# A change to a kernel

A Trainium2 kernel in Tile for eight cores. Each change is traced through the code before it is run; then its result is given, and at the end why.

## The inputs

From the reference program:

~~~python
kernel_name = 'mk_seq_preln_d1_jaxref_r4_ef8656'
~~~

The reference program's inputs, by name, type and shape, before any split over the cores:

~~~text
L0_attn_hidden_states: bfloat16 [1, 2048, 512]
L0_attn_in_proj_w: bfloat16 [512, 2576]
L0_attn_conv_w: bfloat16 [1536, 4]
L0_attn_conv_b: bfloat16 [1536]
L0_attn_dt_bias: bfloat16 [16]
L0_attn_A_log: bfloat16 [16]
L0_attn_D: bfloat16 [16]
L0_attn_norm_w: bfloat16 [1024]
L0_attn_out_proj_w: bfloat16 [1024, 512]
L0_attn_ln1_w: bfloat16 [512]
L0_attn_ln2_w: bfloat16 [512]
L0_attn_gate_w: bfloat16 [512, 2048]
L0_attn_up_w: bfloat16 [512, 2048]
L0_attn_down_w: bfloat16 [2048, 512]
L0_ffn_Wr: bfloat16 [512, 8]
L0_ffn_Wg: bfloat16 [8, 512, 352]
L0_ffn_Wu: bfloat16 [8, 512, 352]
L0_ffn_Wd: bfloat16 [8, 352, 512]
~~~

## The kernel

This version passes the check below. Parts that the changes do not touch are left out, as marked.

~~~python
from contextlib import ExitStack
import numpy as np
import ml_dtypes
import concourse.bass as bass
import concourse.tile as tile
from concourse import mybir
from concourse.kernels.custom_comms.operand import DstId, remote_transfer
from concourse.libnrt import (
    PhysicalAddress,
    get_dma_mask_from_physical,
    logical_to_physical_core_id,
)
BF = mybir.dt.bfloat16
F32 = mybir.dt.float32
U32 = mybir.dt.uint32
AF = mybir.ActivationFunctionType
OP = mybir.AluOpType
AX = mybir.AxisListType
P = 128
NCORE = 8
GROUPS = [list(range(8))]
T = 256
D = 512
H = 16
EPS = 1e-5
NSLOT = 56
PAD = 64
A = "L0_attn_"
def input_shard_spec():
    return {}
def bc(ap, axis, n):
    ap = ap.unsqueeze(axis)
    shape = list(ap.shape)
    shape[axis] = n
    return ap.to_broadcast(shape)
def to_first(arm):
    rank = arm.logical % NCORE
    def route(r):
        src = logical_to_physical_core_id(arm.logical - rank + r, arm.node_id_4, trn_type="TRN2")
        dst = logical_to_physical_core_id(arm.logical - rank, arm.node_id_4, trn_type="TRN2")
        return dst, get_dma_mask_from_physical(src, dst)
    dst, mask = route(rank)
    total = sum(bin(route(r)[1]).count("1") for r in range(NCORE))
    return rank, dst, mask, total
def kernel(tc, ins, outs):
    nc = tc.nc
    out = outs[0]
    bf16 = ml_dtypes.bfloat16
    ident_np = np.eye(P).astype(bf16)
    tri_np = np.triu(np.ones((P, P), np.float32))
    mneg_np = np.where(np.tril(np.ones((P, P)), -1) > 0, -1e30, 0.0).astype(bf16)
    swap_np = np.roll(np.eye(P), 64, axis=1).astype(bf16)
    sel48_np = np.zeros((P, H), np.float32)
    selc_np = np.zeros((2, 64, 4, 2, 64), np.float32)
    for h in range(H):
        b, i = h // 4, h // 2 % 2
        selc_np[b % 2, 3 * H + h, b // 2 * 2 + i, h % 2, :] = 1.0
        for s in range(3):
            sel48_np[s * H + h, h] = sel48_np[64 + s * H + h, h] = 1.0
    selc_np = selc_np.reshape(P, 512).astype(bf16)
    const_np = np.concatenate(
        [ident_np, tri_np.view(bf16), mneg_np, swap_np, sel48_np.astype(bf16)], axis=1)
    NC_ = const_np.shape[1]
    const2_np = np.concatenate(
        [np.triu(np.ones((P, P))).astype(bf16),
         np.tile(np.arange(1, 129, dtype=np.float32), (P, 1)).view(bf16)], axis=1)
    core_np = np.zeros((NCORE, 24), np.float32)
    for r in range(NCORE):
        core_np[r, :r] = 1.0
        core_np[r, 8] = 1.0 if r > 0 else 0.0
        core_np[r, 16:24] = np.arange(8)
    const_d = nc.inline_tensor(const_np, name="c_const")
    selc_d = nc.inline_tensor(selc_np, name="c_selc")
    const2_d = nc.inline_tensor(const2_np, name="c_const2")
    core_d = nc.inline_tensor(core_np.astype(bf16), name="c_core")
    with (
        tc.tile_pool(name="wts", bufs=1) as wp,
        tc.tile_pool(name="const", bufs=1) as cp,
        tc.tile_pool(name="act", bufs=1) as ap_,
        tc.tile_pool(name="wk", bufs=2) as wk,
        tc.tile_pool(name="ps", bufs=8, space=bass.MemoryType.PSUM) as pp,
        ExitStack() as ordered,
    ):
        def bank(dt=F32):
            n = 512 if dt == F32 else 1024
            return pp.tile([P, n], dt, name="bank", tag="bank")
        ET = mybir.EngineType
        ordered.enter_context(tc.manual_schedule(engines={ET.PE, ET.DVE, ET.Activation, ET.Pool, ET.SP}))
        pid = nc.sync.partition_id()
        x = ins[A + "hidden_states"][0]
        xt = cp.tile([P, 2, D], BF, name="xt")
        xh = cp.tile([3, D], BF, name="xh")
        rows = cp.tile([1, 72], BF, name="rows")
        const = cp.tile([P, NC_], BF, name="const")
        vrow = cp.tile([16, P], BF, name="vrow")
        vrow2 = cp.tile([12, P], BF, name="vrow2")
        flag = cp.tile([3, 1], BF, name="flag")
        wrow = cp.tile([12, 512], BF, name="wrow")
        selc = cp.tile([P, 512], BF, name="selc")
        ident = const[:, 0:128]
        tri = const[:, 128:384].bitcast(F32)
        mneg = const[:, 384:512]
        swap = const[:, 512:640]
        sel48 = const[:, 640:656]
        nc.scalar.dma_start(out=const[:], in_=const_d[:, :])
        nc.sync.dma_start(
            out=xt[:], in_=x[bass.ds(pid * T, T), :].rearrange("(c p) d -> p c d", p=P))
        nc.sync.dma_start(out=xh[:], in_=x[bass.ds(((pid + 7) % 8) * T + T - 3, 3), :])
        nc.gpsimd.dma_start(out=wrow[:], in_=ins[A + "conv_w"].rearrange("(t p) k -> t (p k)", p=P))
        nc.gpsimd.dma_start(out=vrow[0:4, :], in_=ins[A + "ln1_w"].rearrange("(k p) -> k p", p=P))
        nc.gpsimd.dma_start(out=vrow[4:16, :], in_=ins[A + "conv_b"].rearrange("(t p) -> t p", p=P))
        nc.scalar.dma_start(out=rows[:, 0:16], in_=ins[A + "dt_bias"][:].unsqueeze(0))
        nc.scalar.dma_start(out=rows[:, 16:32], in_=ins[A + "A_log"][:].unsqueeze(0))
        nc.gpsimd.dma_start(out=rows[:, 32:48], in_=ins[A + "D"][:].unsqueeze(0))
        pid_a = nc.scalar.partition_id()
        nc.scalar.dma_start(out=rows[:, 48:72], in_=core_d[bass.ds(pid_a, 1), :])
        nc.scalar.dma_start(out=flag[:], in_=core_d[bass.ds(pid_a, 1), 8:9].to_broadcast([3, 1]))
        win_d = ins[A + "in_proj_w"].rearrange("(k p) n -> p k n", p=P)
        w_in = wp.tile([P, 4, 1552], BF, name="w_in", tag="WA")
        w_z = wp.tile([P, 4, 1024], BF, name="w_z", tag="WB")
# ... lines 121 to 126 left out
        const2 = cp.tile([P, 384], BF, name="const2")
# ... lines 128 to 130 left out
        wo = wp.tile([P, 8, D], BF, name="wo")
        nc.sync.dma_start(out=wo[:], in_=ins[A + "out_proj_w"].rearrange("(k p) n -> p k n", p=P))
        wgate = wp.tile([P, 4, 2048], BF, name="wgate", tag="WG")
        wup = wp.tile([P, 4, 2048], BF, name="wup", tag="WU")
        gd = ins[A + "gate_w"].rearrange("(k p) n -> p k n", p=P)
        ud = ins[A + "up_w"].rearrange("(k p) n -> p k n", p=P)
        def load_ffn(q):
            s = slice(q * 1024, (q + 1) * 1024)
            nc.sync.dma_start(out=wgate[:, :, s], in_=gd[:, :, s])
            nc.sync.dma_start(out=wup[:, :, s], in_=ud[:, :, s])
        load_ffn(0)
        wdown = wp.tile([P, 16, D], BF, name="wdown")
        wr = cp.tile([P, 4, 8], BF, name="wr")
        st = cp.tile([P, 3, 6], F32, name="st")
        mv = cp.tile([P, 3, 2], F32, name="mv")
        mhalf = cp.tile([P, 3], F32, name="mhalf")
        sc1 = cp.tile([P, 3, 3], F32, name="sc1")
        ones_r = cp.tile([1, P], BF, name="ones_r")
        ones_f = cp.tile([P, P], F32, name="ones_f")
        ones_b = cp.tile([P, 1], BF, name="ones_b")
        warm = cp.tile([P, 4], F32, name="warm")
        nc.gpsimd.memset(mhalf[:], -0.5)
        nc.gpsimd.memset(warm[:], 1.0)
        nc.gpsimd.tensor_tensor(out=warm[:, 1:2], in0=warm[:, 0:1], in1=mhalf[:, 0:1], op=OP.pow)
        nc.scalar.activation(out=warm[:, 2:3], in_=warm[:, 0:1], func=AF.Exp)
        nc.gpsimd.memset(ones_f[:], 1.0)
        nc.gpsimd.memset(ones_b[:], 1.0)
        nc.vector.memset(ones_r[:], 1.0)
        lm = cp.tile([P, 16, 8], F32, name="lm")
        nc.vector.memset(lm[:], 0.0)
        suf = cp.tile([P, 3, 16, 8], F32, name="suf")
        nc.vector.memset(suf[:], 0.0)
        def stats(sl, src):
            nc.vector.bn_stats(out=st[sl], in_=src)
        d3 = cp.tile([P, 2, 2, 4, H], BF, name="d3")
        r1 = cp.tile([P, 2, H], F32, name="r1")
        r2 = cp.tile([P, 2, H], F32, name="r2")
        wz = cp.tile([P, 512], BF, name="wz")
# ... lines 169 to 173 left out
        nc.vector.tensor_scalar(out=sc1[:, 0:2, 0], in0=mv[:, 0:2, 1], scalar1=1.0 + EPS,
                                scalar2=EPS * EPS, op0=OP.mult, op1=OP.add)
        nc.gpsimd.tensor_tensor(out=sc1[:, 0:2, 0], in0=sc1[:, 0:2, 0], in1=mhalf[:, 0:2], op=OP.pow)
        nc.vector.bn_stats(out=st[0:3, 2], in_=xh[:])
        nc.vector.bn_aggr(out=mv[0:3, 2], in_=st[0:3, 2])
        nc.vector.tensor_scalar(out=sc1[0:3, 2, 0:1], in0=mv[0:3, 2, 1:2], scalar1=1.0 + EPS,
                                scalar2=EPS * EPS, op0=OP.mult, op1=OP.add)
        nc.gpsimd.tensor_tensor(out=sc1[0:3, 2, 0:1], in0=sc1[0:3, 2, 0:1], in1=mhalf[0:3, 0:1], op=OP.pow)
        nc.vector.tensor_scalar(out=sc1[:, 0:2, 1], in0=mv[:, 0:2, 1], scalar1=EPS, scalar2=None, op0=OP.add)
        nc.gpsimd.tensor_tensor(out=sc1[:, 0:2, 1], in0=sc1[:, 0:2, 1], in1=mhalf[:, 0:2], op=OP.pow)
        wbank = bank()
        def warm_pe(n):
            for _ in range(n):
                nc.tensor.matmul(wbank[:], lhsT=wz[:, 0:P], rhs=wz[:], start=True, stop=True, skip_group_check=True)
        warm_pe(8)
        ptv_ = bank(BF)
        nc.tensor.transpose(out=ptv_[:, 0:16], in_=vrow[:], identity=ident[0:16, 0:16])
        for k in range(4):
            nc.tensor.transpose(out=ptv_[:, 16 + 12 * k:28 + 12 * k],
                                in_=wrow[:].rearrange("t (p k) -> t k p", k=4)[:, k], identity=ident[0:12, 0:12])
        vT = cp.tile([P, 64], F32, name="vT")
        nc.scalar.copy(out=vT[:], in_=ptv_[:, 0:64])
        ln1, cbf = vT[:, 0:4], vT[:, 4:16]
        cw = vT[:, 16:64].rearrange("p (k t) -> p k t", k=4)
        diag = ap_.tile([P, 12, 4, P], BF, name="diag", tag="bigA")
        warm_pe(8)
        ht = cp.tile([P, 2, D], BF, name="ht")
        hh = cp.tile([3, D], BF, name="hh")
        xn = cp.tile([P, 2, D], F32, name="xn")
        hT = cp.tile([P, 4, 259], BF, name="hT")
# ... lines 204 to 211 left out
        def halo():
            for k in range(4):
                nc.tensor.transpose(out=pthv[:, k, 0:3], in_=hh[:, k * P:(k + 1) * P], identity=ident[0:3, 0:3])
            nc.vector.tensor_tensor(out=hT[:, :, 0:3], in0=pthv[:, :, 0:3], in1=bc(ln1, 2, 3), op=OP.mult)
# ... lines 216 to 226 left out
        bcr = cp.tile([P, 72], F32, name="bcr")
        nc.scalar.copy(out=bcr[:], in_=prow[:, 0:72])
        dtb, alog, dsk = bcr[:, 0:16], bcr[:, 16:32], bcr[:, 32:48]
        coret, iota = bcr[:, 48:64], bcr[:, 64:72]
        ea = cp.tile([P, H], F32, name="ea")
        nc.scalar.activation(out=ea[:], in_=alog, func=AF.Exp)
        recv = ap_.tile([P, 8, 528], BF, name="recv", tag="RA")
        exchange = ExitStack()
        cc = exchange.enter_context(tc.collective(replica_groups=GROUPS, shared_outs=[recv[:]], sems=1))
        def build_diag(eng, t):
            eng.tensor_tensor(out=diag[:, t], in0=bc(ident, 1, 4), in1=bc(cw[:, :, t], 2, P), op=OP.mult)
        for t in range(9):
            build_diag(nc.gpsimd, t)
        def begin(t):
            ps = bank()
            for k in (0, 1):
                nc.tensor.matmul(ps[:, 0:259], lhsT=w_in[:, k, t * P:(t + 1) * P], rhs=hT[:, k, :],
                                 start=(k == 0), stop=False)
            return ps
# ... lines 246 to 251 left out
        dt = cp.tile([P, 2, H], F32, name="dt")
        s_ = [cp.tile([P, 2, H], F32, name=f"sp{i}") for i in range(6)]
        xr, au, u, w1, ln_, dd = s_
        nc.vector.tensor_tensor(out=xr[:], in0=pdt[:, 0:32].rearrange("p (c h) -> p c h", c=2),
                                in1=bc(dtb, 1, 2), op=OP.add)
        nc.vector.scalar_tensor_tensor(out=au[:], in0=xr[:], scalar=-1.0, in1=xr[:], op0=OP.mult, op1=OP.min)
        nc.scalar.activation(out=u[:], in_=au[:], func=AF.Exp)
        nc.vector.tensor_scalar(out=w1[:], in0=u[:], scalar1=2.0, scalar2=None, op0=OP.add)
        nc.vector.reciprocal(out=w1[:], in_=w1[:])
# ... lines 261 to 267 left out
        dA = cp.tile([P, 2, H], F32, name="dA")
        nc.vector.scalar_tensor_tensor(out=dA[:], in0=dt[:], scalar=-1.0, in1=bc(ea[:], 1, 2),
                                       op0=OP.mult, op1=OP.mult)
        nc.vector.scalar_tensor_tensor(out=sc1[:, 0:2, 2], in0=mv[:, 0:2, 0], scalar=-1.0, in1=sc1[:, 0:2, 1],
# ... lines 272 to 274 left out
        pre = ap_.tile([P, 12, 259], BF, name="pre", tag="Q0")
        cact = ap_.tile([P, 12, T], BF, name="cact", tag="Q1")
        conv_dve = ()
        def in_proj(t):
            ps = begun.pop(t) if t in begun else begin(t)
            for k in (2, 3):
                nc.tensor.matmul(ps[:, 0:259], lhsT=w_in[:, k, t * P:(t + 1) * P], rhs=hT[:, k, :],
                                 start=False, stop=(k == 3))
            if t not in (6, 7):
                nc.scalar.copy(out=pre[:, t], in_=ps[:, 0:259])
            else:
                nc.vector.tensor_copy(out=pre[:, t], in_=ps[:, 0:259])
        def conv_act(t, pcv):
            nc.scalar.activation(out=cact[:, t], in_=pcv[:, 0:T], func=AF.Silu, bias=cbf[:, t:t + 1])
        def conv(t):
            if t in conv_dve:
                acc = wk.tile([P, T], F32, name="acc", tag="bk", bufs=7)
                nc.vector.tensor_scalar(out=acc[:], in0=pre[:, t, 0:T], scalar1=cw[:, 0, t:t + 1], scalar2=None,
                                        op0=OP.mult)
                for k in range(1, 4):
                    nc.vector.scalar_tensor_tensor(out=acc[:], in0=pre[:, t, k:k + T], scalar=cw[:, k, t:t + 1],
                                                   in1=acc[:], op0=OP.mult, op1=OP.add)
                conv_act(t, acc)
                return
            pcv = bank()
            for k in range(4):
                nc.tensor.matmul(pcv[:, 0:T], lhsT=diag[:, t, k, :], rhs=pre[:, t, k:k + T],
                                 start=(k == 0), stop=(k == 3))
            conv_act(t, pcv)
# ... lines 304 to 313 left out
        dA2 = dA[:].rearrange("p c h -> p (c h)")
        nc.tensor.matmul(pc[:, 0:32], lhsT=tri, rhs=dA2, start=True, stop=True)
        nc.tensor.matmul(pc[:, 32:64], lhsT=ones_f[:], rhs=dA2, start=True, stop=True)
        dac = cp.tile([P, 2, H], F32, name="dac")
        tot = cp.tile([P, 2, H], F32, name="tot")
        nc.vector.tensor_copy(out=dac[:].rearrange("p c h -> p (c h)"), in_=pc[:, 0:32])
        nc.vector.tensor_copy(out=tot[:].rearrange("p c h -> p (c h)"), in_=pc[:, 32:64])
        dif = cp.tile([P, 48], F32, name="dif")
        dsc = cp.tile([P, 48], F32, name="dsc")
        totc = dif[:, 32:48].rearrange("p (c t) -> p c t", c=2)
        nc.vector.tensor_tensor(out=dif[:, 0:32].rearrange("p (c h) -> p c h", c=2), in0=tot[:], in1=dac[:],
                                op=OP.subtract)
        for hf in range(2):
            rs_ = slice(hf * 64, (hf + 1) * 64)
            nc.vector.tensor_copy(
                out=totc[rs_], in_=tot[rs_].rearrange("p c (t f) -> p c t f", f=2)[:, :, :, hf])
        nc.vector.tensor_copy(out=d3[:, :, 0, 0], in_=dac[:])
        nc.vector.tensor_tensor(out=r1[:], in0=dac[:], in1=d3[:, :, 0, 0], op=OP.subtract)
        nc.scalar.activation(out=dsc[:], in_=dif[:], func=AF.Exp)
        nc.scalar.activation(out=d3[:, :, 0, 3], in_=dac[:], func=AF.Exp)
        ds = dsc[:, 0:32].rearrange("p (c h) -> p c h", c=2)
        cdec = dsc[:, 32:48].rearrange("p (c t) -> p c t", c=2)
        dtd = cp.tile([P, 2, H], BF, name="dtd")
        in_proj(5)
        xb_tok = ap_.tile([P, 2, 512], BF, name="xb_tok")
        for c in range(2):
            pt = bank(BF)
            for t in range(4):
                nc.tensor.transpose(out=pt[:, t * P:(t + 1) * P], in_=cact[:, t, c * P:(c + 1) * P],
                                    identity=ident)
            nc.vector.tensor_copy(out=xb_tok[:, c], in_=pt[:, 0:512])
        nc.vector.tensor_tensor(out=dtd[:], in0=ds, in1=dt[:], op=OP.mult)
        def heads(tile_, c):
            return tile_[:, c].rearrange("p (g j n) -> p g j n", g=4, j=4)
        def per_head(s, c):
            return bc(s[:, c].rearrange("p (g j) -> p g j", g=4), 3, 64)
        xdtd = ap_.tile([P, 2, 1024], BF, name="xdtd", tag="Q2")
        xdt = ap_.tile([P, 2, 1024], BF, name="xdt", tag="Q3")
        xD = ap_.tile([P, 2, 1024], BF, name="xD", tag="Q4")
        xvs = [bc(xb_tok[:, c, 0:256].rearrange("p (g n) -> p g n", g=4), 2, 4) for c in range(2)]
        for eng, c, gs in ((nc.gpsimd, 1, slice(0, 3)), (nc.vector, 0, slice(0, 4)), (nc.vector, 1, slice(3, 4))):
            eng.tensor_tensor(out=heads(xdtd, c)[:, gs], in0=xvs[c][:, gs], in1=per_head(dtd, c)[:, gs], op=OP.mult)
        def skip(c):
            nc.gpsimd.tensor_tensor(out=heads(xD, c), in0=xvs[c],
                                    in1=bc(dsk.rearrange("p (g j) -> p g j", g=4), 3, 64), op=OP.mult)
        skip(0)
        conv(4)
        in_proj(6)
        conv(5)
        in_proj(7)
        nc.vector.tensor_copy(out=d3[:, :, 0, 1], in_=r1[:])
        nc.vector.tensor_tensor(out=r2[:], in0=r1[:], in1=d3[:, :, 0, 1], op=OP.subtract)
        nc.vector.tensor_copy(out=d3[:, :, 0, 2], in_=r2[:])
        nc.vector.tensor_copy(out=d3[:, :, 1], in_=d3[:, :, 0])
        pst = []
        for c in range(2):
            ps = bank()
            for g in range(4):
                for hf in range(2):
                    nc.tensor.matmul(
                        ps[hf * 64:(hf + 1) * 64, g * P:(g + 1) * P].rearrange("p (a n) -> p a n", a=2),
                        lhsT=xb_tok[:, c, 256 + g * 64:256 + (g + 1) * 64],
                        rhs=xdtd[:, c, g * 256:(g + 1) * 256].rearrange("p (a f n) -> p a f n", a=2, f=2)[:, :, hf],
                        start=True, stop=True, skip_group_check=True)
            pst.append(ps)
        stA = ap_.tile([P, 8, 64], F32, name="stA", tag="ST")
        send = ap_.tile([P, 528], BF, name="send")
        nc.scalar.copy(out=stA[:].rearrange("p k n -> p (k n)"), in_=pst[0][:])
        stmp = ap_.tile([P, 8, 64], F32, name="stmp", tag="SB")
        nc.vector.tensor_tensor(out=stmp[:], in0=pst[0][:].rearrange("p (k n) -> p k n", k=8),
                                in1=bc(cdec[:, 1], 2, 64), op=OP.mult)
        nc.vector.tensor_tensor(out=send[:, 0:512].rearrange("p (n k) -> p k n", k=8), in0=stmp[:],
                                in1=pst[1][:].rearrange("p (k n) -> p k n", k=8), op=OP.add)
        nc.vector.tensor_tensor(out=send[:, 512:528].bitcast(F32), in0=totc[:, 0], in1=totc[:, 1], op=OP.add)
        zs = ap_.tile([P, 8, T], BF, name="zs", tag="Q5")
        mt = ap_.tile([P, 2, H, P], BF, name="mt", tag="MT")
        cs = ap_.tile([P, 8, T], BF, name="cs", tag="Q6")
        inc = cc.remote_dma_broadcast_einops(recv[:], send[:], remote_sem=cc.sems[0],
                                             repeat="R p f -> S p R f")
        nc.gpsimd.memset(wgate[:, 0, 1024:1026], 0.0)
        load_ffn(1)
        nc.sync.dma_start(out=wdown[:], in_=ins[A + "down_w"].rearrange("(k p) n -> p k n", p=P))
        nc.sync.dma_start(out=wr[:], in_=ins["L0_ffn_Wr"].rearrange("(k p) e -> p k e", p=P))
        skip(1)
        for c in range(2):
            nc.gpsimd.tensor_tensor(out=heads(xdt, c), in0=xvs[c], in1=per_head(dt, c), op=OP.mult)
        pv2 = bank(BF)
        nc.tensor.transpose(out=pv2[:, 0:12], in_=vrow2[:], identity=ident[0:12, 0:12])
        vT2 = cp.tile([P, 12], F32, name="vT2")
        nc.vector.tensor_copy(out=vT2[:], in_=pv2[:, 0:12])
        ln2, nw = vT2[:, 0:4], vT2[:, 4:12]
        conv(6)
        in_proj(8)
        pbs = bank()
        nc.tensor.matmul(pbs[:].rearrange("p (a t) -> p a t", a=2), lhsT=swap, rhs=cact[:, 2:4], start=True,
                         stop=True)
        bsw = cp.tile([P, 2, T], BF, name="bsw")
        nc.scalar.copy(out=bsw[:].rearrange("p a t -> p (a t)"), in_=pbs[:])
        conv(7)
        in_proj(9)
        pd = bank(BF)
        for c in range(2):
            nc.tensor.transpose(out=pd[:, c * P:(c + 1) * P],
                                in_=d3[:, c].rearrange("p r s h -> p (r s h)"), identity=ident)
        dbank = {}
        def decay_init(c, gp):
            dbank[c, gp] = [bank() for hf in range(2)]
            for hf, ps in enumerate(dbank[c, gp]):
                h0 = 8 * gp + hf
                nc.vector.tensor_tensor(out=ps[:].rearrange("p (j q) -> p j q", j=4), in0=bc(mneg, 1, 4),
                                        in1=bc(dac[:, c, h0:h0 + 7:2], 2, P), op=OP.subtract)
        dT = cp.tile([P, 2, P], BF, name="dT")
        nc.vector.tensor_copy(out=dT[:].rearrange("p c t -> p (c t)"), in_=pd[:, 0:256])
        dTn = cp.tile([P, 2, P], BF, name="dTn")
        nc.scalar.activation(out=dTn[:].rearrange("p c t -> p (c t)"), in_=pd[:, 0:256], func=AF.Copy, scale=-1.0)
        build_diag(nc.vector, 11)
        conv(8)
# ... lines 431 to 437 left out
        def z_proj(b):
            ps = bank()
            for i in range(2):
                for k in range(4):
                    nc.tensor.matmul(ps[:, i * T:(i + 1) * T],
                                     lhsT=w_z[:, k, (2 * b + i) * P:(2 * b + i + 1) * P],
                                     rhs=hT[:, k, 3:259], start=(k == 0), stop=(k == 3))
            th = wk.tile([P, 512], BF, name="th", tag="bk", bufs=7)
            nc.scalar.activation(out=th[:], in_=ps[:], func=AF.Tanh, scale=0.5)
            zps[b] = ps, th
        def z_gate(b):
            ps, th = zps.pop(b)
            nc.vector.scalar_tensor_tensor(out=zs[:, 2 * b:2 * b + 2].rearrange("p a t -> p (a t)"), in0=th[:],
                                           scalar=1.0, in1=ps[:], op0=OP.add, op1=OP.mult)
        def scale_wo(ks):
            for k in ks:
                nc.gpsimd.tensor_tensor(out=wo[:, k], in0=wo[:, k], in1=nw[:, k:k + 1].to_broadcast([P, D]),
                                        op=OP.mult)
        scale_wo(range(4))
        def half(hf, n=48):
            return slice(hf * 64, hf * 64 + n)
        dps = {}
        def decay(c, gp):
            dve = (c, gp) in dbank
            pss = dbank.pop((c, gp)) if dve else [bank() for hf in range(2)]
            psv = [ps[:].rearrange("p (j q) -> p j q", j=4) for ps in pss]
            for j in range(4):
                for hf in range(2):
                    nc.tensor.matmul(psv[hf][:, j], lhsT=bc(sel48[half(hf), 8 * gp + hf + 2 * j], 1, P),
                                     rhs=dT[half(hf), c], start=not dve and j == 0, stop=dve and j == 3,
                                     skip_group_check=True)
            for hf in () if dve else range(2):
                h0 = 8 * gp + hf
                nc.tensor.matmul(psv[hf], lhsT=dTn[half(hf), c], rhs=bc(sel48[half(hf), h0:h0 + 7:2], 2, P),
                                 start=False, stop=False, skip_group_check=True)
            for hf in () if dve else range(2):
                nc.tensor.matmul(psv[hf], lhsT=ident, rhs=bc(mneg, 1, 4), start=False, stop=True,
                                 skip_group_check=True)
            pgs = [bank() for hf in range(2)]
            for gl in range(2):
                for hf in range(2):
                    hs = half(hf, 64)
                    g = 2 * gp + gl
                    bt = cact[hs, 2 + gp] if gl == hf else bsw[hs, gp]
                    nc.tensor.matmul(pgs[hf][:, gl * 256:(gl + 1) * 256].rearrange("p (a q) -> p a q", a=2),
                                     lhsT=bt[:, c * P:(c + 1) * P],
                                     rhs=cact[hs, 4 + 2 * g:6 + 2 * g, c * P:(c + 1) * P], start=True, stop=True,
                                     skip_group_check=True)
            dps[c, gp] = pss, pgs
        def decay_exp(c, gp):
            pss, pgs = dps.pop((c, gp))
            lxs = []
            for hf in range(2):
                lx = wk.tile([P, 512], BF, name="lx", tag="bk", bufs=7)
                nc.scalar.activation(out=lx[:], in_=pss[hf][:], func=AF.Exp)
                lxs.append(lx)
            dps[c, gp] = pgs, lxs
        def decay_mul(c, gp):
            us = [2 * gp, 2 * gp + 1]
            pgs, lxs = dps.pop((c, gp))
            for hf in range(2):
                nc.vector.tensor_tensor(out=mt[:, c, 4 * us[hf]:4 * us[hf] + 4].rearrange("p j q -> p (j q)"),
                                        in0=pgs[hf][:], in1=lxs[hf][:], op=OP.mult)
        def cscale(bp):
            ps = [bank() for _ in range(2)]
            for i in range(2):
                for r in range(2):
                    blk = 2 * bp + i
                    nc.tensor.matmul(ps[r][:, i * T:(i + 1) * T], lhsT=selc[half(r, 64), blk * P:(blk + 1) * P],
                                     rhs=dT[half(r, 64)].rearrange("p c t -> p (c t)"), start=True, stop=True,
                                     skip_group_check=True)
            for r in range(2):
                b = 2 * bp + r
                nc.vector.tensor_tensor(out=cs[:, 2 * b:2 * b + 2], in0=cact[:, 4 + 2 * b:6 + 2 * b],
                                        in1=ps[r][:].rearrange("p (a t) -> p a t", a=2), op=OP.mult)
        prev = ap_.tile([P, 2, 8, 64], BF, name="prev")
        wgt = cp.tile([P, 8, 8], BF, name="wgt")
        wex = cp.tile([P, 8, 8], F32, name="wex")
        def weigh():
            nc.vector.tensor_tensor(out=lm[:, 0:8], in0=recv[:, :, 512:528].bitcast(F32),
                                    in1=bc(coret[:, 0:8], 2, 8), op=OP.mult)
            nc.vector.tensor_tensor(out=suf[:, 0, 0:8], in0=lm[:, 1:9], in1=lm[:, 2:10], op=OP.add)
            nc.vector.tensor_tensor(out=suf[:, 1, 0:8], in0=suf[:, 0, 0:8], in1=suf[:, 0, 2:10], op=OP.add)
            nc.vector.tensor_tensor(out=suf[:, 2, 0:8], in0=suf[:, 1, 0:8], in1=suf[:, 1, 4:12], op=OP.add)
            nc.scalar.activation(out=wex[:], in_=suf[:, 2, 0:8], func=AF.Exp)
            nc.vector.tensor_tensor(out=wgt[:], in0=wex[:], in1=bc(coret[:, 0:8], 2, 8), op=OP.mult)
            for j in range(7):
                nc.vector.tensor_tensor(out=recv[:, j, 0:512].rearrange("p (n k) -> p n k", k=8),
                                        in0=recv[:, j, 0:512].rearrange("p (n k) -> p n k", k=8),
                                        in1=bc(wgt[:, j], 1, 64), op=OP.mult)
        def entering():
            pp_ = bank()
            order = range(7)
            for i, j in enumerate(order):
                nc.tensor.matmul(pp_[:], lhsT=ident, rhs=recv[:, j, 0:512], start=(i == 0), stop=(i == 6))
            nc.scalar.copy(out=prev[:, 0], in_=pp_[:].rearrange("p (n k) -> p k n", k=8))
            ptmp = ap_.tile([P, 8, 64], F32, name="ptmp", tag="SB")
            nc.gpsimd.tensor_tensor(out=ptmp[:], in0=prev[:, 0], in1=bc(cdec[:, 0], 2, 64), op=OP.mult)
            nc.gpsimd.tensor_tensor(out=prev[:, 1], in0=ptmp[:], in1=stA[:], op=OP.add)
        yz = ap_.tile([P, 8, T], BF, name="yz", tag="Q7")
        sq = ap_.tile([P, 8, T], BF, name="sq", tag="SQ")
        ybk = [[None, None], [None, None]]
        def y_diag(c, bs=range(2)):
            for b in bs:
                py = bank()
                for i in range(4):
                    k = 4 * b + i
                    nc.tensor.matmul(py[:, i * P:(i + 1) * P], lhsT=xD[:, c, k * P:(k + 1) * P],
                                     rhs=ident, start=(i == 0), stop=False, skip_group_check=True)
                for i in range(4):
                    for f in range(2):
                        h = 8 * b + 2 * i + f
                        nc.tensor.matmul(py[f * 64:(f + 1) * 64, i * P:(i + 1) * P],
                                         lhsT=xdt[:, c, h * 64:(h + 1) * 64], rhs=mt[:, c, 8 * b + 4 * f + i],
                                         start=False, stop=False, skip_group_check=True)
                ybk[c][b] = py
        def y_off(c, bs=range(2)):
            cc_ = slice(c * P, (c + 1) * P)
            for b in bs:
                py = ybk[c][b]
                for i in range(4):
                    for f in range(2):
                        t = 4 * b + i
                        fs = slice(f * 64, (f + 1) * 64)
                        nc.tensor.matmul(py[fs, i * P:(i + 1) * P], lhsT=prev[fs, c, t, :],
                                         rhs=cs[fs, t, cc_], start=False, stop=True, skip_group_check=True)
                nc.vector.tensor_tensor(out=yz[:, 4 * b:4 * b + 4, cc_],
                                        in0=py[:].rearrange("p (a t) -> p a t", a=4),
                                        in1=zs[:, 4 * b:4 * b + 4, cc_], op=OP.mult)
                nc.scalar.activation(out=sq[:, 4 * b:4 * b + 4, cc_], in_=yz[:, 4 * b:4 * b + 4, cc_],
                                     func=AF.Square)
        cscale(0)
        cscale(1)
        decay(0, 0)
        decay_exp(0, 0)
        z_proj(0)
        decay_mul(0, 0)
        decay(0, 1)
        decay_exp(0, 1)
        decay_mul(0, 1)
        z_gate(0)
        z_proj(1)
        cc.wait_inc(cc.sems[0], inc, acquire=[recv[:]])
        exchange.close()
        scale_wo(range(4, 8))
        weigh()
        y_diag(0)
        z_gate(1)
        z_proj(2)
        z_gate(2)
        z_proj(3)
        z_gate(3)
        h1 = xn
        h2T = cp.tile([P, 2, 4, P], BF, name="h2T")
        xh1 = xn
        def out_proj(c, h2=None):
            po = bank()
            pss = bank()
            for k in range(8):
                if k == 5 and h2 is not None:
                    transpose_h2(0, h2)
                nc.tensor.matmul(po[:], lhsT=yz[:, k, c * P:(c + 1) * P], rhs=wo[:, k],
                                 start=(k == 0), stop=(k == 7))
            for k in range(8):
                nc.tensor.matmul(pss[:, 0:1], lhsT=sq[:, k, c * P:(c + 1) * P], rhs=ones_b[:],
                                 start=(k == 0), stop=(k == 7))
            rs = wk.tile([P, 4], F32, name="rs")
            nc.vector.tensor_scalar(out=rs[:, 0:1], in0=pss[:, 0:1], scalar1=1.0 / 1024, scalar2=4 * EPS,
                                    op0=OP.mult, op1=OP.add)
            nc.gpsimd.tensor_tensor(out=rs[:, 0:1], in0=rs[:, 0:1], in1=mhalf[:, 0:1], op=OP.pow)
            return po, rs
        def norm2(c, po, rs):
            nc.vector.scalar_tensor_tensor(out=h1[:, c], in0=po[:], scalar=rs[:, 0:1], in1=xn[:, c],
                                           op0=OP.mult, op1=OP.add)
            junk = wk.tile([P, D], BF, name="junk", tag="bk", bufs=7)
            nc.scalar.activation(out=junk[:], in_=h1[:, c], func=AF.Square, accum_out=rs[:, 1:2])
        def norm2_stat(c, rs):
            nc.vector.tensor_scalar(out=rs[:, 2:3], in0=rs[:, 1:2], scalar1=1.0 / D, scalar2=EPS,
                                    op0=OP.mult, op1=OP.add)
            nc.gpsimd.tensor_tensor(out=rs[:, 2:3], in0=rs[:, 2:3], in1=mhalf[:, 0:1], op=OP.pow)
        def norm2_scale(c, rs):
            h2 = wk.tile([P, D], BF, name="h2", tag="bk", bufs=7)
            nc.vector.tensor_scalar(out=h2[:], in0=h1[:, c], scalar1=rs[:, 2:3], scalar2=None, op0=OP.mult)
            return h2
        def residual(c):
            nc.gpsimd.tensor_tensor(out=xh1[:, c], in0=h1[:, c], in1=xt[:, c], op=OP.add)
        def transpose_h2(c, h2):
            pt = bank(BF)
            ptv = pt[:, 0:512].rearrange("p (k t) -> p k t", k=4)
            for k in range(4):
                nc.tensor.transpose(out=ptv[:, k, :], in_=h2[:, k * P:(k + 1) * P], identity=ident)
            for ks in (slice(0, 2), slice(2, 4)):
                nc.vector.tensor_tensor(out=h2T[:, c, ks], in0=ptv[:, ks], in1=bc(ln2[:, ks], 2, P), op=OP.mult)
        entering()
        decay(1, 0)
        decay_exp(1, 0)
        y_off(0)
        decay_mul(1, 0)
        decay(1, 1)
        decay_exp(1, 1)
        nc.scalar.activation(out=warm[:, 3:4], in_=warm[:, 0:1], func=AF.Silu)
        for c in range(2):
            nc.scalar.activation(out=xn[:, c], in_=xt[:, c], func=AF.Identity, scale=sc1[:, c, 1:2],
                                 bias=sc1[:, c, 2:3])
        decay_mul(1, 1)
        po0 = out_proj(0)
        y_diag(1, [0])
        norm2(0, *po0)
        y_off(1, [0])
        y_diag(1, [1])
        norm2_stat(0, po0[1])
        y_off(1, [1])
        h2s = [norm2_scale(0, po0[1])]
        po1 = out_proj(1, h2s[0])
        fa = ap_.tile([P, 2, 16, P], BF, name="fa", tag="MT")
        sgs = {}
        def ffn_gate(c, b):
            pg = bank()
            for i in range(4):
                for k in range(4):
                    nc.tensor.matmul(pg[:, i * P:(i + 1) * P], lhsT=wgate[:, k, (4 * b + i) * P:(4 * b + i + 1) * P],
                                     rhs=h2T[:, c, k], start=(k == 0), stop=(k == 3))
            sgs[c, b] = sg = wk.tile([P, 512], BF, name="sg", tag="bk", bufs=7)
            nc.scalar.activation(out=sg[:], in_=pg[:], func=AF.Silu)
        def ffn_up(c, b):
            pu = bank()
            for i in range(4):
                for k in range(4):
                    nc.tensor.matmul(pu[:, i * P:(i + 1) * P], lhsT=wup[:, k, (4 * b + i) * P:(4 * b + i + 1) * P],
                                     rhs=h2T[:, c, k], start=(k == 0), stop=(k == 3))
            nc.vector.tensor_tensor(out=fa[:, c, 4 * b:4 * b + 4].rearrange("p f t -> p (f t)"), in0=pu[:],
                                    in1=sgs.pop((c, b))[:], op=OP.mult)
        def ffn(c, b):
            ffn_gate(c, b)
            ffn_up(c, b)
        wg, wu = [], []
        for q in range(4):
            for i, (nm, lst) in enumerate((("Wg", wg), ("Wu", wu))):
                w = ap_.tile([P, 8, 352], BF, name=f"{nm}{q}", tag=f"Q{(0, 2, 3, 4, 1, 6, 5, 7)[2 * q + i]}")
# ... lines 677 to 681 left out
        for i, tg in enumerate(("WA", "WB")):
            w = wp.tile([P, 4, 3, D], BF, name=f"wd{i}", tag=tg)
# ... lines 684 to 689 left out
        xnT = cp.tile([P, 2, 4, P], BF, name="xnT")
        cT = cp.tile([8, 2, P], BF, name="cT")
        x2 = xn
        xnT = cp.tile([P, 2, 4, P], BF, name="xnT")
        S = ap_.tile([P, 2, 8, PAD], BF, name="S", tag="SB")
        STt = ap_.tile([P, 2, 4, P], BF, name="STt", tag="ST")
        nc.gpsimd.memset(S[:, :, :, NSLOT:], 0.0)
        xg = ap_.tile([P, 2, 4, 8 * NSLOT], BF, name="xg", tag="bigA")
        posm = cp.tile([P, 2, 8], F32, name="posm")
        cmb = cp.tile([P, 2, 8], BF, name="cmb")
        sel = cp.tile([P, 2, 8], BF, name="sel")
        xn2s = {}
        pdns = {}
        def down_half(c, half):
            if half == 0:
                pdns[c] = bank()
            pdn = pdns[c]
            for k in range(8 * half, 8 * half + 8):
                nc.tensor.matmul(pdn[:], lhsT=fa[:, c, k], rhs=wdown[:, k], start=(k == 0), stop=(k == 15))
        def down(c):
            pdn = pdns[c]
            nc.vector.tensor_tensor(out=x2[:, c], in0=pdn[:], in1=xh1[:, c], op=OP.add)
            s6 = wk.tile([P, 6], F32, name="s6")
            m2 = wk.tile([P, 4], F32, name="m2")
            nc.vector.bn_stats(out=s6[:], in_=x2[:, c])
            nc.vector.bn_aggr(out=m2[:, 0:2], in_=s6[:])
            nc.vector.tensor_scalar(out=m2[:, 2:3], in0=m2[:, 1:2], scalar1=EPS, scalar2=None, op0=OP.add)
            nc.gpsimd.tensor_tensor(out=m2[:, 2:3], in0=m2[:, 2:3], in1=mhalf[:, 0:1], op=OP.pow)
            xn2s[c] = xn2 = cp.tile([P, D], BF, name=f"xn2{c}")
            nc.vector.tensor_scalar(out=xn2[:], in0=x2[:, c], scalar1=m2[:, 0:1], scalar2=m2[:, 2:3],
                                    op0=OP.subtract, op1=OP.mult)
        def transpose_x2(c):
            xn2 = xn2s[c]
            pt = bank(BF)
            ptv = pt[:, 0:512].rearrange("p (k t) -> p k t", k=4)
            for k in range(4):
                nc.tensor.transpose(out=ptv[:, k, :], in_=xn2[:, k * P:(k + 1) * P], identity=ident)
            nc.vector.tensor_copy(out=xnT[:, c], in_=ptv)
        def route(c):
# ... lines 729 to 731 left out
            lg = wk.tile([P, 8], F32, name="lg")
            top = wk.tile([P, 8], F32, name="top")
            idx = wk.tile([P, 8], U32, name="idx")
            idf = wk.tile([P, 2], F32, name="idf")
            pb = wk.tile([P, 4], F32, name="pb")
            oh = wk.tile([P, 2, 8], F32, name="oh")
# ... lines 738 to 741 left out
            nc.vector.tensor_tensor(out=pb[:, 0:1], in0=top[:, 1:2], in1=top[:, 0:1], op=OP.subtract)
            nc.scalar.activation(out=pb[:, 1:2], in_=pb[:, 0:1], func=AF.Tanh, scale=0.5)
            nc.vector.tensor_scalar(out=pb[:, 2:3], in0=pb[:, 1:2], scalar1=-0.5, scalar2=0.5, op0=OP.mult,
                                    op1=OP.add)
# ... lines 746 to 752 left out
        def place(c):
            pos = bank()
            nc.tensor.matmul(pos[:, 0:8], lhsT=trib, rhs=sel[:, c], start=True, stop=True)
            nc.vector.tensor_tensor(out=posm[:, c], in0=pos[:, 0:8], in1=sel[:, c], op=OP.mult)
        def select(c, b, rnd):
            lo = rnd * NSLOT
            nc.vector.tensor_tensor(out=S[:, b, :, 0:NSLOT], in0=bc(iota1[:, lo:lo + NSLOT], 1, 8), in1=bc(posm[:, c], 2, NSLOT),
                                    op=OP.is_equal)
        def gather(c, b):
            for k in range(4):
                ps = bank()
                n = 8 * NSLOT
                nc.tensor.matmul(ps[:, 0:n].rearrange("p (e s) -> p e s", e=8),
                                 lhsT=xn2s[c][:, k * P:(k + 1) * P], rhs=S[:, b, :, 0:NSLOT], start=True, stop=True)
                if k % 2:
                    nc.scalar.copy(out=xg[:, b, k], in_=ps[:, 0:n])
                else:
                    nc.vector.tensor_copy(out=xg[:, b, k], in_=ps[:, 0:n])
        def weight(c, b):
            sw = wk.tile([P, 8, PAD], BF, name="sw", tag="bk", bufs=7)
            nc.vector.tensor_tensor(out=sw[:], in0=S[:, b], in1=bc(cmb[:, c], 2, PAD), op=OP.mult)
            return sw
        def weight_t(b, sw):
            pt = bank(BF)
            swf = sw[:].rearrange("p e s -> p (e s)")
            for q in range(4):
                nc.tensor.transpose(out=pt[:, q * P:(q + 1) * P], in_=swf[:, q * P:(q + 1) * P], identity=ident)
            nc.vector.tensor_copy(out=STt[:, b].rearrange("p q t -> p (q t)"), in_=pt[:, 0:512])
        moe_sb = wp.tile([P, 2, 7, 512], BF, name="moe_sb", tag="WG")
        hs = [moe_sb[:, c, 0:3].rearrange("p a b -> p (a b)").rearrange("p (e i s) -> p e i s", e=8, i=3)
              for c in range(2)]
        ysb = [moe_sb[:, c, 3:7] for c in range(2)]
        def clear_pads():
            for c in range(2):
                nc.gpsimd.memset(hs[c][:, :, :, NSLOT:].rearrange("p e i s -> p (e i) s"), 0.0)
        def expert_up(b, q):
# ... lines 789 to 801 left out
            sg = wk.tile([P, 512], BF, name="sg", tag="bk", bufs=7)
            nc.scalar.activation(out=sg[:, 0:n], in_=pg[:, 0:n], func=AF.Silu)
            nc.vector.tensor_tensor(out=hs[b][:, 2 * q:2 * q + 2].rearrange("p e i s -> p (e i) s")[:, :, 0:NSLOT],
                                    in0=pu[:, 0:n].rearrange("p (a s) -> p a s", a=6),
                                    in1=sg[:, 0:n].rearrange("p (a s) -> p a s", a=6), op=OP.mult)
        def expert_down(b, q, cols=slice(0, D)):
            py = bank()
            for i in range(3):
                for e2 in range(2):
                    e = 2 * q + e2
                    nc.tensor.matmul(py[e2 * 64:(e2 + 1) * 64, cols], lhsT=hs[b][:, e, i], rhs=wds[e][:, i, cols],
                                     start=(i == 0), stop=(i == 2), skip_group_check=True)
            if q % 2:
                nc.vector.tensor_copy(out=ysb[b][:, q, cols], in_=py[:, cols])
            else:
                nc.scalar.copy(out=ysb[b][:, q, cols], in_=py[:, cols])
        def scatter(b, cols=slice(0, D)):
            pf = bank()
            for q in range(4):
                nc.tensor.matmul(pf[:, cols], lhsT=STt[:, b, q], rhs=ysb[b][:, q, cols], start=(q == 0),
                                 stop=(q == 3))
            return pf
        def overflowing():
            cnt = bank()
            nc.tensor.matmul(cnt[0:1, 0:16], lhsT=ones_b[:], rhs=sel[:].rearrange("p c e -> p (c e)"), start=True,
                             stop=True)
            over = cp.tile([1, 2], F32, name="over")
            overi = cp.tile([1, 1], mybir.dt.int32, name="overi")
            nc.vector.tensor_reduce(out=over[:, 0:1], in_=cnt[0:1, 0:16], axis=AX.X, op=OP.max)
            nc.vector.tensor_scalar(out=overi[:], in0=over[:, 0:1], scalar1=float(NSLOT), scalar2=None, op0=OP.is_gt)
            return overi
        def overflow():
# ... lines 834 to 837 left out
            with tc.For_i(0, 4, hint_engines=()) as j:
                for half in range(2):
                    hid = []
                    for i in range(3):
# ... lines 842 to 849 left out
                        sg = wk.tile([P, 512], BF, name="sg", tag="bk", bufs=7)
# ... lines 851 to 863 left out
        every = [ap_.tile([P, 8, D], BF, name="every0", tag="MT"), wp.tile([P, 8, D], BF, name="every1", tag="WU")]
        gathering = ExitStack()
        def send_out(s, c, cols=slice(0, D)):
            for arm in tc.SwitchCoreId([ET.Pool], n=256):
                rank, dst, mask, total = to_first(arm)
                pa = PhysicalAddress.from_phys(dst)
                gc.remote_dma_fused([remote_transfer(
                    dst_ids=[DstId(rid=pa.rid, pnc=pa.pnc)], dma_engine_mask=mask, remote_sem=gc.sems[s].sem,
                    src=fin[:, c, cols], dst=every[c][:, rank, cols])])
                if rank == 0:
                    gc.wait_inc(gc.sems[s], total, acquire=[every[c][:, :, cols]])
            nc.sync.dma_start(out=out[0].rearrange("(r c p) d -> c p r d", r=8, c=2)[c][:, :, cols],
                              in_=every[c][:, :, cols])
        fin = ap_.tile([P, 2, D], BF, name="fin", tag="RA")
# ... lines 878 to 948 left out
~~~

## The check

Each version is built for the chip and then run in the instruction-level simulator with its race detector on. The run must end, and the outputs must be finite and agree with the reference within bounds. A version can fail by a data race, a semaphore race, a deadlock, NaN or inf, wrong values, a read of memory that it has not written, or a refusal by the build. The simulator fills memory that was never written with NaN and refuses most reads of bytes that still belong to an earlier tile. Tile gives a tile its slot at its first write; tiles of one tag take their slots in the order in which the code first writes them, while other ready work may be reordered; a deadlock over slots is found when the kernel is built.

## Change 1, to the kernel above

~~~diff
--- before.py
+++ after.py
@@ -59,7 +59,8 @@
             sel48_np[s * H + h, h] = sel48_np[64 + s * H + h, h] = 1.0
     selc_np = selc_np.reshape(P, 512).astype(bf16)
     const_np = np.concatenate(
-        [ident_np, tri_np.view(bf16), mneg_np, swap_np, sel48_np.astype(bf16)], axis=1)
+        [ident_np, tri_np.view(bf16), mneg_np, swap_np, sel48_np.astype(bf16),
+         np.tile(np.eye(64), (2, 1)).astype(bf16)], axis=1)
     NC_ = const_np.shape[1]
     const2_np = np.concatenate(
         [np.triu(np.ones((P, P))).astype(bf16),
@@ -102,6 +103,7 @@
         mneg = const[:, 384:512]
         swap = const[:, 512:640]
         sel48 = const[:, 640:656]
+        fold = const[:, 656:720]
         nc.scalar.dma_start(out=const[:], in_=const_d[:, :])
         nc.sync.dma_start(
             out=xt[:], in_=x[bass.ds(pid * T, T), :].rearrange("(c p) d -> p c d", p=P))
@@ -349,14 +351,17 @@
             return bc(s[:, c].rearrange("p (g j) -> p g j", g=4), 3, 64)
         xdtd = ap_.tile([P, 2, 1024], BF, name="xdtd", tag="Q2")
         xdt = ap_.tile([P, 2, 1024], BF, name="xdt", tag="Q3")
-        xD = ap_.tile([P, 2, 1024], BF, name="xD", tag="Q4")
+        dhalf = cp.tile([P, 2, 4], F32, name="dhalf")
+        dm = ap_.tile([P, 2, 2, P], BF, name="dm", tag="Q4")
         xvs = [bc(xb_tok[:, c, 0:256].rearrange("p (g n) -> p g n", g=4), 2, 4) for c in range(2)]
         for eng, c, gs in ((nc.gpsimd, 1, slice(0, 3)), (nc.vector, 0, slice(0, 4)), (nc.vector, 1, slice(3, 4))):
             eng.tensor_tensor(out=heads(xdtd, c)[:, gs], in0=xvs[c][:, gs], in1=per_head(dtd, c)[:, gs], op=OP.mult)
-        def skip(c):
-            nc.gpsimd.tensor_tensor(out=heads(xD, c), in0=xvs[c],
-                                    in1=bc(dsk.rearrange("p (g j) -> p g j", g=4), 3, 64), op=OP.mult)
-        skip(0)
+        for hf in range(2):
+            rs_ = slice(hf * 64, (hf + 1) * 64)
+            nc.gpsimd.tensor_copy(out=dhalf[rs_],
+                                  in_=dsk[rs_].rearrange("p (b f j) -> p b f j", b=2, f=2)[:, :, hf])
+        nc.gpsimd.tensor_tensor(out=dm[:].rearrange("p b a (f n) -> p (b a f) n", f=2), in0=bc(fold, 1, 8),
+                                in1=bc(dhalf[:].rearrange("p b j -> p (b j)"), 2, 64), op=OP.mult)
         conv(4)
         in_proj(6)
         conv(5)
@@ -394,7 +399,6 @@
         load_ffn(1)
         nc.sync.dma_start(out=wdown[:], in_=ins[A + "down_w"].rearrange("(k p) n -> p k n", p=P))
         nc.sync.dma_start(out=wr[:], in_=ins["L0_ffn_Wr"].rearrange("(k p) e -> p k e", p=P))
-        skip(1)
         for c in range(2):
             nc.gpsimd.tensor_tensor(out=heads(xdt, c), in0=xvs[c], in1=per_head(dt, c), op=OP.mult)
         pv2 = bank(BF)
@@ -537,20 +541,24 @@
         yz = ap_.tile([P, 8, T], BF, name="yz", tag="Q7")
         sq = ap_.tile([P, 8, T], BF, name="sq", tag="SQ")
         ybk = [[None, None], [None, None]]
+        def y_skip(c):
+            ybk[c] = [bank() for _ in range(2)]
+            for n in range(4):
+                for b in range(2):
+                    i = (n + 2 * b) % 4
+                    hs = half(i // 2, 64)
+                    nc.tensor.matmul(ybk[c][b][:, i * P:(i + 1) * P], lhsT=dm[hs, b, i % 2],
+                                     rhs=cact[hs, b, c * P:(c + 1) * P], start=(n == 0), stop=False,
+                                     skip_group_check=True)
         def y_diag(c, bs=range(2)):
             for b in bs:
-                py = bank()
-                for i in range(4):
-                    k = 4 * b + i
-                    nc.tensor.matmul(py[:, i * P:(i + 1) * P], lhsT=xD[:, c, k * P:(k + 1) * P],
-                                     rhs=ident, start=(i == 0), stop=False, skip_group_check=True)
+                py = ybk[c][b]
                 for i in range(4):
                     for f in range(2):
                         h = 8 * b + 2 * i + f
                         nc.tensor.matmul(py[f * 64:(f + 1) * 64, i * P:(i + 1) * P],
                                          lhsT=xdt[:, c, h * 64:(h + 1) * 64], rhs=mt[:, c, 8 * b + 4 * f + i],
                                          start=False, stop=False, skip_group_check=True)
-                ybk[c][b] = py
         def y_off(c, bs=range(2)):
             cc_ = slice(c * P, (c + 1) * P)
             for b in bs:
@@ -581,6 +589,7 @@
         exchange.close()
         scale_wo(range(4, 8))
         weigh()
+        y_skip(0)
         y_diag(0)
         z_gate(1)
         z_proj(2)
@@ -641,6 +650,7 @@
                                  bias=sc1[:, c, 2:3])
         decay_mul(1, 1)
         po0 = out_proj(0)
+        y_skip(1)
         y_diag(1, [0])
         norm2(0, *po0)
         y_off(1, [0])
~~~

### Trace

1. The diff, hunk by hunk.
   - `const_np` gains `np.tile(np.eye(64), (2, 1))`, so `NC_` grows.
   - `fold = const[:, 656:720]` is a new view of `const`.
   - `xD` (tag Q4) and `skip` go away. `dhalf` (cp, F32 [128,2,4]) and `dm` (tag Q4, bf16 [128,2,2,128]) come in, written by three Pool instructions.
   - `skip(1)` after the broadcast is removed.
   - `y_skip(c)` allocates both `ybk[c]` banks and issues eight K=64 matmuls. `y_diag` no longer allocates or opens the banks.
   - `y_skip(0)` goes before `y_diag(0)`, and `y_skip(1)` after `out_proj(0)`.

2. Constant widths. ident is 128, tri viewed as bf16 is 256, mneg 128, swap 128 and sel48 16, which sum to 656. The new block is [128,64], so `NC_` = 720 and 656:720 is exactly that block. All pieces are bf16. The tile uses `NC_`, and one DMA, `nc.scalar.dma_start(out=const[:], in_=const_d[:, :])`, fills all of it. Closed.

3. Space. The Q4 slot is also used by Wu1, [128,8,352] bf16 = 5632 B, so shrinking its first tile from 4096 B to 1024 B changes nothing there. `const` grows by 128 B and `dhalf` is 32 B per partition. The full total cannot be formed, and the growth is small.

4. `dhalf`. For hf=0 partitions 0:64 take `dsk` viewed as (b f j) with f=0: heads 8b+j, i.e. 0..3 and 8..11. For hf=1 partitions 64:128 take 8b+4+j: 4..7 and 12..15. Both shapes are [64,2,4]. The source is `bcr[:, 32:48]`, written by `nc.scalar.copy(out=bcr[:], in_=prow[:, 0:72])`, in SBUF. Pool may read it. All 128 partitions are written before `dm` reads them.

5. `dm`. The output view is [128,8,64] over (b a f), n. `in0` is fold repeated 8 times, and `in1` is `dhalf` flattened to b*4+j and broadcast over 64. The flat index (b,a,f) = 4b+2a+f gives j=2a+f. Thus on half hf, `dm[n', b, a, f*64+n]` = eye[n',n] * D[8b+4hf+2a+f]. All operands are in SBUF on matching partitions, so Pool is legal. The Trainium skill's GPSIMD page warns that consecutive Pool instructions do not order different Q7 cores. Here each partition reads its own partition's `dhalf`, and Tile tracks the dependency as well.

6. Does `y_skip` compute the old term? The old block k=4b+i held heads 2k+f = 8b+2i+f, with x group g = h//4 = 2b + i//2. The group's 64 channels are transposed from `cact` tile g//2 = b, starting at partition (i//2)*64. The new rhs is `cact[hs, b, ...]` with `hs = half(i // 2, 64)`: the same channels. The lhsT `dm[hs, b, i % 2]` carries D[8b+4(i//2)+2(i%2)+f] = D[8b+2i+f]. For i=3, b=1, f=1: 8+4+2+1 = 15, and the old head is 8+6+1 = 15. The output partition f*64+n and columns i*128 match. Precision is no worse, since the D*x product is no longer rounded to bf16 before the matmul.

7. Trips by hand, as (bank, columns, rows):
   - n=0: (b0, i0, low), (b1, i2, high).
   - n=1: (b0, i1, low), (b1, i3, high).
   - n=2: (b0, i2, high), (b1, i0, low).
   - n=3: (b0, i3, high), (b1, i1, low).
   
   Every bank gets all four column blocks. `start=(n == 0)` occurs once per bank, as its first matmul. By the Trainium skill's PSUM page it clears the bits of the whole bank over the four quadrants, so n=1..3 overwrite their blocks and `y_diag` with `start=False` adds. No later start falls on those banks before `y_off` finishes. Values hold.

8. Could two row tiles collide in a bank? Bank b0 is written by low rows at n=1 and by high rows at n=2, with all 128 output partitions each time. The PSUM page warns that TensorE writes from different row tiles into one bank × quadrant at the same time raise a collision. Consecutive matmuls never share a bank from different row tiles: between (n=1, b0, low) and (n=2, b0, high) stands (n=1, b1, high). That middle matmul occupies the high rows, so the n=2 matmul streams behind it. The TensorE page says that matmuls start and complete in program order, so the low b0 matmul ends no later than the middle one, behind which the high b0 writes follow.

9. The other bank's switch: (n=1, b1, high), then (n=2, b0, high), then (n=2, b1, low). The low one cannot start before the second, which streams behind the first on the same rows. By the same reasoning the write windows do not overlap. The margin is one matmul and no semaphore guards it, so a checker that demands an explicit order between row tiles would still object. This remains the one open risk.

10. The neighbours. `y_diag` uses `lhsT=xdt[:, c, ...]` with K=128, occupying all rows, so it cannot run beside a K=64 tile. Before `y_skip(1)` stands the K=128 `ones_b` chain of `out_proj(0)`, into its own bank.

11. PSUM slots. `y_skip(0)` takes two banks where `y_diag(0)` took two, with the same first-write order b0, b1. At `y_skip(1)`, the `decay(1, 1)` banks have readers earlier in the code, `ybk[0]` was read in `y_off(0)`, and `pss` is read inside `out_proj(0)`. Only `po` waits for `norm2(0)`. Thus three banks are live, one more than before. `y_off(1, [0])` frees one, and `out_proj(1)` with `transpose_h2` adds three, staying below eight. No slot release depends on an instruction behind the waiting one. Closed.

12. Lifetimes. `cact` (Q1) is now read until `y_skip(1)`, later than `decay(1, 1)`. Wg2 takes Q1 and Wu1 takes Q4, and both tiles are created after `out_proj(1)` in the code, so their loads wait for releases that come earlier. Wg1 on Q3 already waits for `xdt`, which `y_diag(1, [1])` reads still later. No cycle and no stale read.

13. Removed Pool work. No explicit wait belonged to `skip`, and `xD` has no remaining printed reader. `half` is defined before `y_skip`, and the later reuse of that name is local to `down_half` and `overflow`. The exchange's `cc.wait_inc` and its semaphore are untouched.

14. Weighing. Algebra, start bits, slots and lifetimes close. The riskiest new access is the second row tile writing a `ybk[c][b]` bank. It is closed by the interleave `i = (n + 2 * b) % 4` with in-order matmul completion. A bank conflict reported there is the leading alternative; a pass is the forecast.

Verdict before the run: it passes the check (chance of passing: 69 in 100).

### Result

The version failed with a data race.

~~~text
concourse.bass_interp.WorkerRaceCondition: Worker process crashed during simulation: 1 (exit code 1), 2 (exit code 1), 3 (exit code 1), 4 (exit code 1), 5 (exit code 1), 6 (exit code 1), 7 (exit code 1), 8 (exit code 1)
Worker 1 raised bass_rust.PsumBankConflict: PSUM bank conflict (core 0): PE WRITE(bank_658) and the earlier PE WRITE(bank_658) both use PSUM bank 2, partitions 0-31, and nothing orders them: the earlier instruction is PE instruction #444 and engine PE is only synchronized with PE instructions through #374. PSUM collision: two Tensor Engine matmuls from different row tiles (stationary operands at SBUF partitions 0 and 64, tiling mode 64x128) write the same PSUM bank quadrant (partitions 0-127 and 0-127) without ordering. The PE array runs different row tiles of one tiling mode concurrently; on  [cut]
Prior Instruction I-662 :  PE Matmult out=[dt.float32@bank_658_set+128:[[512, 128], [1, 128]]] in=[dt.bfloat16@cact_306_set:[[3072, 64], [1, 128]], dt.bfloat16@dm_395_set+128:[[512, 64], [1, 128]]] start_tensor_calc=False stop_tensor_calc=False tile_size=(64, 128) tile_position=(0, 0) ldweights=False  layer=timed_kernel
Current Instruction I-664 :  PE Matmult out=[dt.float32@bank_658_set+256:[[512, 128], [1, 128]]] in=[dt.bfloat16@cact_306_set+196608:[[3072, 64], [1, 128]], dt.bfloat16@dm_395_set+32768:[[512, 64], [1, 128]]] start_tensor_calc=False stop_tensor_calc=False tile_size=(64, 128) tile_position=(64, 0) ldweights=False  layer=timed_kernel
Prior Instruction Traceback:
File "kernel.py", line 592, in kernel
y_skip(0)
File "kernel.py", line 550, in y_skip
nc.tensor.matmul(ybk[c][b][:, i * P:(i + 1) * P], lhsT=dm[hs, b, i % 2],
~~~

## Trying a fix

Step 9's open risk, on step 8's pair: I-662 (n=1, b=0, position (0, 0)) and I-664 (n=2, b=0, (64, 0)) share bank_658. The message's #444 lies past the synchronized #374; issue order gives no completion wait. Zero-padded K=128 operands remove both row tiles, for either c.

~~~diff
--- before.py
+++ after.py
@@ -352,6 +352,7 @@
         xdtd = ap_.tile([P, 2, 1024], BF, name="xdtd", tag="Q2")
         xdt = ap_.tile([P, 2, 1024], BF, name="xdt", tag="Q3")
-        dhalf = cp.tile([P, 2, 4], F32, name="dhalf")
-        dm = ap_.tile([P, 2, 2, P], BF, name="dm", tag="Q4")
+        dhalf = cp.tile([P, 2, 2, 4], F32, name="dhalf")
+        nc.vector.memset(dhalf[:], 0.0)
+        dm = ap_.tile([P, 2, 4, P], BF, name="dm", tag="Q4")
         xvs = [bc(xb_tok[:, c, 0:256].rearrange("p (g n) -> p g n", g=4), 2, 4) for c in range(2)]
         for eng, c, gs in ((nc.gpsimd, 1, slice(0, 3)), (nc.vector, 0, slice(0, 4)), (nc.vector, 1, slice(3, 4))):
@@ -359,8 +360,8 @@
         for hf in range(2):
             rs_ = slice(hf * 64, (hf + 1) * 64)
-            nc.gpsimd.tensor_copy(out=dhalf[rs_],
+            nc.gpsimd.tensor_copy(out=dhalf[rs_, :, hf],
                                   in_=dsk[rs_].rearrange("p (b f j) -> p b f j", b=2, f=2)[:, :, hf])
-        nc.gpsimd.tensor_tensor(out=dm[:].rearrange("p b a (f n) -> p (b a f) n", f=2), in0=bc(fold, 1, 8),
-                                in1=bc(dhalf[:].rearrange("p b j -> p (b j)"), 2, 64), op=OP.mult)
+        nc.gpsimd.tensor_tensor(out=dm[:].rearrange("p b a (f n) -> p (b a f) n", f=2), in0=bc(fold, 1, 16),
+                                in1=bc(dhalf[:].rearrange("p b f j -> p (b f j)"), 2, 64), op=OP.mult)
         conv(4)
         in_proj(6)
@@ -547,7 +548,6 @@
                 for b in range(2):
                     i = (n + 2 * b) % 4
-                    hs = half(i // 2, 64)
-                    nc.tensor.matmul(ybk[c][b][:, i * P:(i + 1) * P], lhsT=dm[hs, b, i % 2],
-                                     rhs=cact[hs, b, c * P:(c + 1) * P], start=(n == 0), stop=False,
+                    nc.tensor.matmul(ybk[c][b][:, i * P:(i + 1) * P], lhsT=dm[:, b, i],
+                                     rhs=cact[:, b, c * P:(c + 1) * P], start=(n == 0), stop=False,
                                      skip_group_check=True)
         def y_diag(c, bs=range(2)):
~~~

All eight matmuls of each y_skip now use one 128-row tile, so no two row tiles of y_skip meet in a bank. Row 8b+2i+f of dhalf is nonzero only on half i // 2, and the zeros multiply finite cact values. dm takes 2048 B of Q4's 5632 B; dhalf grows by 32 B. The remaining risks are the Vector-to-Pool order on dhalf, which Tile tracks, and a later fault that the stop hid, such as slots near y_skip(1). Chance of passing: 88 in 100.

The patched version passed the check.

The run confirms that the race is gone and that no second fault was hidden behind it; the patched version was not run on a chip. The patch cures the fault: the `y_skip` matmuls now use all 128 rows. It gives up the K=64 halves and any overlap between them, pads half of each `dm` operand with zeros, and adds one Vector memset. Both calls of `y_skip` are mended, and no other printed place needs it.

## Why change 1 failed

The deciding rule is on the Trainium skill's PSUM page: different row tiles must not write one bank × quadrant at the same time, and software must order them. Queue order is all that Tile gives two such writes into one tile with no other engine's access between them.

Before the change, `lhsT=xD[:, c, k * P:(k + 1) * P]` with `rhs=ident` took all 128 partitions, so the blocks that opened a bank came from a single row tile.

Chip: the same page measured error 1004 at 4 or more fp32 columns per matmul when such writes collide. Whether this interleave overlaps in time was not run.

The trace in hindsight. Step 8 asked the right question and closed it wrongly: "the n=2 matmul streams behind it". It took in-order start and completion as separation of writes. In-order completion lets an earlier matmul still be writing when a later one on other rows begins. Here a matmul on the second writer's own rows stands between the two, so the order gives at most a margin in time, which is not the synchronization that the rule asks for. Listing `hs` for b=0 from `i = (n + 2 * b) % 4` gives low, low, high, high, with no wait on the way, and that already shows the fault.

Step 9 repeated the argument, yet named the demand for explicit order that the checker made. Step 14 called it closed all the same.

Step 11's count stands: `po` and both new banks make three, one more than before, because `y_diag(1, [1])` formerly took its bank only later. The patched version keeps that count and passes.

Step 5's first ground does not hold, although it did not decide the case. The Q7 cores are counted from an operand's start partition, so the `dhalf` copy that starts at partition 64 runs on other cores than the part of the `dm` instruction that reads those partitions. That each partition reads its own partition's `dhalf` therefore orders nothing; only the dependency that Tile tracks does.

To carry over. When a change splits K so that matmuls sit in different row tiles (here at SBUF partitions 0 and 64), list the row tile of every write into each PSUM bank. Writes from two row tiles of one tiling mode into one bank × quadrant need a real wait or an explicit drain between them; program order and an intervening matmul are neither.
